# A change to a kernel

A Trainium2 kernel in raw Bass. Each change is traced through the code before it is run; then its result is given, and at the end why.

## The inputs

From the reference program:

~~~python
kernel_name = 'mk_adaln_d1_jaxref_r8_6d157e'
~~~

The reference program's inputs, by name, type and shape:

~~~text
L0_attn_x: float32 [2, 1024, 128]
L0_attn_Wk: float32 [128, 128]
L0_attn_Wq: float32 [128, 128]
L0_attn_Wv: float32 [128, 128]
L0_attn_Wo: float32 [128, 128]
L0_attn_bo: float32 [128]
L0_attn_kln_w: float32 [8]
L0_attn_kln_b: float32 [8]
L0_attn_qln_w: float32 [8]
L0_attn_qln_b: float32 [8]
L0_ffn_router_w: float32 [128, 8]
L0_ffn_w1: float32 [8, 128, 512]
L0_ffn_b1: float32 [8, 512]
L0_ffn_w2: float32 [8, 512, 128]
L0_ffn_b2: float32 [8, 128]
L0_c: float32 [2, 128]
L0_wmod: float32 [128, 768]
~~~

## The kernel

This version passes the check below. Parts that the changes do not touch are left out, as marked.

~~~python
from contextlib import ExitStack
import concourse.bass as bass
from concourse import mybir
F32 = mybir.dt.float32
BF16 = mybir.dt.bfloat16
I32 = mybir.dt.int32
U32 = mybir.dt.uint32
ALU = mybir.AluOpType
ACT = mybir.ActivationFunctionType
AX = mybir.AxisListType
P = 128
EPS = 1e-5
NEG = -1e30
FAR = 1e6
# ... lines 15 to 19 left out
def adaln_block(nc, x, Wk, Wq, Wv, Wo, bo, kln_w, kln_b, qln_w, qln_b,
                router_w, w1, b1, w2, b2, c, wmod, out):
    B, T, D = x.shape
    HD = kln_w.shape[0]
    H = D // HD
    E = router_w.shape[1]
    F = w1.shape[2]
    FC = F // P
    NT = T // P
    TT = B * NT
    CAP = B * T // E
    NS = E * CAP
    SPE = CAP // P
    NP = H // 2
    SCALE = 1.0 / float(HD) ** 0.5
    XW = D + 4
    assert D == P and HD == 8 and E == 8 and NT == 8 and T * 4 == 8 * 512
# ... lines 37 to 44 left out
    ROUNDS = ([(0, p, ALL_QUERIES, 0, NT) for p in range(NP)]
              + [(1, p, FIRST_HALF, 0, NT // 2) for p in range(NP)]
              + [(1, p, SECOND_HALF, NT // 2, NT // 2) for p in range(NP)])
    NR = len(ROUNDS)
    NU = [len(r[2]) for r in ROUNDS]
    FIRST = [sum(NU[:r]) for r in range(NR + 1)]
    WHERE = [(r, u) for r in range(NR) for u in range(NU[r])]
    TOTAL = len(WHERE)
# ... lines 53 to 59 left out
    STAGES = TT // 4
    STEPS = ["turn", "project", "modulate", "turn_h", "logits", "counts"]
    ORDER = [(0, "turn"), (1, "turn"), (0, "project"), (0, "modulate"), (0, "turn_h"), (0, "logits"),
             (0, "counts"), (1, "project"), (1, "modulate"), (1, "turn_h"), (1, "logits"), (1, "counts"),
             (2, "turn"), (2, "project"), (2, "modulate"), (2, "turn_h"), (2, "logits"), (2, "counts")]
    ORDER += [(3, step) for step in STEPS]
    ON_PE = [step for step in ORDER if step[1] != "modulate"]
    SIDE = {(0, 2): ("parts", 0), (0, 6): ("parts", 1), (1, 2): ("parts", 2), (1, 6): ("parts", 3),
            (2, 2): ("rows", 0), (3, 2): ("bias", 0), (3, 6): ("bias", 1)}
    for item, at in zip(ORDER, ((9, 0), (16, 0), (16, 1), (16, 2), (17, 2), (17, 4), (18, 0), (18, 3), (19, 0),
                                (19, 4), (19, 6), (20, 2), (20, 5), (21, 0), (21, 1), (22, 2), (22, 4), (23, 0))):
        SIDE[at] = item
# ... lines 72 to 78 stand in the diff
            return ctx.enter_context(nc.sbuf_tensor(name, shape, dt))
        def ps(name, shape):
            return ctx.enter_context(nc.psum_tensor(name, shape, F32))
        def sem(name):
            return ctx.enter_context(nc.semaphore(name))
        psS = [ps("psS0", [P, 2, 512]), ps("psS1", [P, 2, 512])]
        psO = [ps("psO0", [P, 512]), ps("psO1", [P, 512])]
        psN = ps("psN", [P, 512])
        psM = ps("psM", [P, 512])
        ident = sb("ident", [P, P])
        onesb = sb("onesb", [P, P], BF16)
        upper = sb("upper", [P, P], BF16)
        e8 = sb("e8", [HD, P])
        mask = sb("mask", [P, T])
        desc8 = sb("desc8", [P, NT, E])
        tokid = sb("tokid", [P, TT])
        zeros = sb("zeros", [P, XW * SPE])
        epsc = sb("epsc", [P, 1])
        warm = sb("warm", [P, 1])
        xt = sb("xt", [P, TT, D])
        wst = sb("wst", [P, 2, D])
        wmean = sb("wmean", [P, 2 * H])
        wcen = sb("wcen", [P, 2, D])
        wqk = sb("wqk", [P, 2, D])
        wv = sb("wv", [P, D])
        wo = sb("wo", [P, D])
        bob = sb("bob", [P, D])
        lnr = sb("lnr", [4, HD])
        lnb = sb("lnb", [1, 4, HD])
        crow = sb("crow", [B, D])
        wm = sb("wm", [P, 6 * D])
        rw = sb("rw", [P, E])
        b1r = sb("b1r", [E, F])
        cT = sb("cT", [P, B])
        silu = sb("silu", [P, 3, B])
        silub = sb("silub", [P, B, P])
        sT = sb("sT", [P, B])
# ... lines 116 to 119 left out
        modr = sb("modr", [P, B, 4, D])
        gsign = sb("gsign", [P, B, 2, D])
# ... lines 122 to 125 left out
        flag = sb("flag", [1, 1], I32)
# ... lines 127 to 129 left out
        xn = sb("xn", [P, NT, D])
        hT = sb("hT", [P, T])
# ... lines 132 to 135 left out
        qkn = sb("qkn", [P, NT, 2, D])
        qkf = sb("qkf", [P, 2, 512])
        res = sb("res", [P, 2, 512])
        parts = sb("parts", [P, 2, 3, T], BF16)
        stack = [sb(f"stack{b}", [P, 2, NP, T], BF16) for b in range(B)]
        qz = sb("qz", [P, 2, 2, T], BF16)
# ... lines 142 to 144 left out
        mparts = parts[:, :, :, :].rearrange("p a n t -> p (a n t)")[0:H, 0:3 * T].rearrange("p (n t) -> p n t", n=3)
# ... lines 146 to 151 left out
        attn = sb("attn", [P, NT, D])
        attnT = sb("attnT", [P, T])
        h2 = sb("h2", [P, NT, XW])
# ... lines 155 to 157 left out
        oh = sb("oh", [P, STAGES, 4, E], BF16)
        ohs32 = sb("ohs32", [P, 3, E])
        ohsum = sb("ohsum", [P, 3, E], BF16)
        slot = sb("slot", [P, TT], U32)
# ... lines 162 to 174 stand in the diff
        l_x = [sem(f"l_x{b}") for b in range(B)]
        l_qkv = sem("l_qkv")
        l_late = sem("l_late")
        l_ffn = sem("l_ffn")
# ... lines 179 to 207 left out
        k_st = [sem(f"k_st{b}") for b in range(B)]
# ... lines 209 to 220 left out
        q_z = sem("q_z")
        st_d = [sem(f"st_d{b}") for b in range(B)]
# ... lines 223 to 229 left out
        m_d = [sem(f"m_d{b}") for b in range(B)]
        s_mm = sem("s_mm")
        s_exp = sem("s_exp")
        s_mask = sem("s_mask")
        s_pv = sem("s_pv")
        o_cp = sem("o_cp")
        o_mm = sem("o_mm")
# ... lines 237 to 247 stand in the diff
        h_mm = sem("h_mm")
        h_a = sem("h_a")
# ... lines 250 to 263 stand in the diff
                order = (Q_PART, K_PART)[a]
                for g in range(2):
                    for n in range(TERMS):
                        if order[n] == part:
                            at = 64 * g + HD * n
                            engine.dma_start(stack[b][at:at + HD, a, :, :],
                                             parts[64 * g:64 * g + 64, a, part, :]).then_inc(placed, 16)
        @block.sync
        def _(sp):
            sp.dma_start(crow[:, :], c).then_inc(l_small, 16)
            sp.dma_start(xt[:, 0:NT, :], x[0].rearrange("(t p) d -> p t d", p=P)).then_inc(l_x[0], 16)
            for n, v in enumerate((qln_w, qln_b, kln_w, kln_b)):
                sp.dma_start(lnr[n:n + 1, :], v.rearrange("(a s) -> a s", a=1)).then_inc(l_small, 16)
            sp.dma_start(b1r[:, :], b1).then_inc(l_small, 16)
            sp.dma_start(wm[:, :], wmod).then_inc(l_wm, 16)
            for n, w in enumerate((Wq, Wk)):
                sp.dma_start(wst[:, n, :], w).then_inc(l_qkv, 16)
            sp.dma_start(wv[:, :], Wv).then_inc(l_qkv, 16)
            for n, v in enumerate((qln_w, qln_b, kln_w, kln_b)):
                sp.dma_start(lnb[:, n, :], v.rearrange("(a s) -> a s", a=1)).then_inc(l_late, 16)
            for b in range(1, B):
                sp.dma_start(xt[:, b * NT:(b + 1) * NT, :],
                             x[b].rearrange("(t p) d -> p t d", p=P)).then_inc(l_x[b], 16)
            sp.dma_start(wo[:, :], Wo).then_inc(l_late, 16)
            sp.dma_start(bob[:, :], bo.partition_broadcast(P)).then_inc(l_late, 16)
            sp.dma_start(rw[:, :], router_w).then_inc(l_late, 16)
            def stack_shift(b):
                sp.wait_ge(m_p, 3 * (b + 1))
                for g in range(2):
                    for n in range(3):
                        at = 64 * g + KM + n
                        sp.dma_start(stack[b][at:at + 1, 0, :, :],
                                     mparts[NP * g:NP * g + NP, n, :]).then_inc(m_d[b], 16)
            sp.wait_ge(k_st[0], 1)
            sp.wait_ge(q_r, 4)
            stack_part(sp, 0, 0, st_d[0])
            sp.wait_ge(q_2, 4)
# ... lines 301 to 310 stand in the diff
            sp.dma_start(b2b[:, :, :].rearrange("p e d -> p (e d)"),
                         b2.rearrange("e d -> (e d)").partition_broadcast(P)).then_inc(l_b2, 16)
            sp.wait_ge(k_st[1], 1)
            sp.wait_ge(b_3, 4)
            for part in range(3):
                stack_part(sp, 1, part, st_d[1])
            with sp.If(general != 0):
                stack_shift(1)
# ... lines 319 to 336 stand in the diff
            def link(ins):
                chain[0] += 1
                ins.then_inc(g_ch, 1)
                pool.wait_ge(g_ch, chain[0])
            def fill_stack(b):
                for a, value in enumerate((0.0, BF16_ONES)):
                    ins = nc.gpsimd.memset(stack[b][:, a, :, :].rearrange("p h t -> p (h t)").bitcast(F32), value)
                ins.then_inc(k_st[b], 1)
            link(nc.gpsimd.memset(ident[:, :], 0.0))
            nc.gpsimd.affine_select(out=ident[:, :], in_=ident[:, :], compare_op=ALU.not_equal, fill=1.0, base=0,
# ... lines 347 to 353 left out
            nc.gpsimd.memset(zeros[:, :], 0.0).then_inc(k_pool, 1)
            nc.gpsimd.memset(onesb[:, :], 1.0).then_inc(k_pool, 1)
# ... lines 356 to 359 left out
            nc.gpsimd.affine_select(out=upper[:, :], in_=onesb[:, 0:P], compare_op=ALU.is_ge, fill=0.0, base=0,
                                    pattern=[[1, P]], channel_multiplier=-1).then_inc(v_set, 1)
            link(nc.gpsimd.memset(mask[:, :], 0.0))
            nc.gpsimd.affine_select(out=mask[:, T - P:T], in_=mask[:, T - P:T], compare_op=ALU.is_ge, fill=NEG,
# ... lines 364 to 368 left out
            def third_parts():
                for n in range(4):
                    half, a = divmod(n, 2)
                    pool.wait_ge(q_2, n + 1)
                    nc.gpsimd.tensor_tensor(parts[:, a, 2, 512 * half:512 * half + 512], res[:, n % 2, :],
                                            parts[:, a, 1, 512 * half:512 * half + 512],
                                            ALU.subtract).then_inc(q_3, 1)
            def scatter(t):
                stage = t // 4
# ... lines 378 to 385 stand in the diff
                sent = 0
                for n in range(TOTAL):
                    r, u = WHERE[n]
                    if masked(n):
# ... lines 390 to 394 left out
                                ins = nc.gpsimd.affine_select(
                                    out=v, in_=v, compare_op=ALU.is_ge, fill=0.0, base=0,
                                    pattern=[[0, 2], [1, P]], channel_multiplier=-1)
                            at += count * P
# ... lines 399 to 405 stand in the diff
                return sent
            third_parts()
            pool.wait_ge(q_3, 4)
            stack_part(pool, 0, 2, st_g)
            stack_part(pool, 0, 1, st_g, sides=(1,))
            fill_stack(1)
# ... lines 412 to 426 stand in the diff
            nc.scalar.activation(silu[:, 0, :], cT[:, :], ACT.Exp, scale=-1.0).then_inc(c_exp, 1)
            def token_std(count, tiles):
                act.wait_ge(n_mv, count)
# ... lines 430 to 432 left out
            token_std(1, slice(0, NT))
            act.wait_ge(c_modc, 1)
            def router_exp(stage):
                act.wait_ge(t_l, stage + 1)
                tiles = slice(4 * (stage % 2), 4 * (stage % 2) + 4)
                nc.scalar.activation(rt[:, 1, tiles, :], rt[:, 0, tiles, :], ACT.Exp).then_inc(t_e, 1)
            def modulate(b, half, src):
# ... lines 440 to 443 left out
                nc.scalar.activation(hT[:, 512 * half:512 * half + 512], src[:, :], ACT.Identity,
                                     bias=modc[:, 0, b:b + 1], scale=modc[:, 1, b:b + 1]).then_inc(n_h, 1)
            def squares(b):
                for n in range(4):
# ... lines 448 to 450 left out
                    nc.scalar.activation(sq[:, n % 2, :], psS[n // 2][:, n % 2, :],
# ... lines 452 to 456 left out
                nc.scalar.activation(std[:, :], var[:, :, :].rearrange("p a c -> p (a c)"), ACT.Sqrt,
                                     bias=epsc[:, :], scale=1.0 / HD).then_inc(q_std, 1)
            def copy_v(b, src):
                for n in range(2):
                    act.wait_ge(v_mm, 2 * b + n + 1)
                    t0 = b * NT + 4 * n
                    nc.scalar.activation(v9[:, t0:t0 + 4, :, 0:HD],
                                         src[n][:, :].rearrange("p (t h s) -> p t h s", t=4, h=H),
                                         ACT.Copy).then_inc(v_cp, 1)
            def second(n):
                half, a = divmod(n, 2)
                act.wait_ge(q_r, n + 1)
                nc.scalar.activation(parts[:, a, 1, 512 * half:512 * half + 512], res[:, n % 2, :],
                                     ACT.Copy).then_inc(q_2, 1)
            for half in range(2):
                modulate(0, half, (psN, psM)[half])
            token_std(2, slice(0, NT))
            squares(0)
            copy_v(0, psO)
            for n in range(4):
# ... lines 477 to 480 left out
                nc.scalar.activation(qkf[:, n % 2, :], (psN, psM)[n % 2][:, :], ACT.Identity,
                                     bias=lncol[:, 2 * a + 1:2 * a + 2],
                                     scale=lncol[:, 2 * a:2 * a + 1]).then_inc(q_f, 1)
                if n >= 1:
                    second(n - 1)
                if n == 3:
                    modulate(1, 0, psO[0])
            second(3)
            modulate(1, 1, psO[1])
# ... lines 490 to 492 left out
            copy_v(1, (psN, psM))
            act.wait_ge(c_mr, 1)
            for b in range(B):
                ins = nc.scalar.activation(modr[:, b, :, :].rearrange("p a d -> p (a d)"), psO[b][:, :], ACT.Copy)
            ins.then_inc(c_mc, 1)
            for n in range(TOTAL):
                w = width(n)
                act.wait_ge(s_mm, n + 1)
                if n >= NPB:
                    act.wait_ge(s_pv, n - NPB + 1)
                nc.scalar.activation(pbuf[n % NPB][:, :, 0:w], psS[n % 2][:, :, 0:w], ACT.Exp).then_inc(s_exp, 1)
                if WHERE[n] in ROUTER_EXP:
                    router_exp(ROUTER_EXP[WHERE[n]])
            act.wait_ge(a_ch, 1)
            nc.scalar.activation(warm[:, :], epsc[:, :], ACT.Sqrt).then_inc(a_ch, 1)
            token_std(3, slice(4, NT))
# ... lines 509 to 529 stand in the diff
            V = nc.vector
            def link(ins):
                chain[0] += 1
                ins.then_inc(v_ch, 1)
                dve.wait_ge(v_ch, chain[0])
            def rsqrt(v, scale, a, y, t, r):
                link(V.tensor_scalar(a, v, scale, EPS, ALU.mult, ALU.add))
                link(V.tensor_scalar(t.bitcast(I32), a.bitcast(I32), 1, None, ALU.arith_shift_right))
                link(V.tensor_scalar(y.bitcast(I32), t.bitcast(I32), -1.0, float(0x5f3759df), ALU.mult, ALU.add))
                for i in range(3):
                    link(V.tensor_tensor(t, y, y, ALU.mult))
                    link(V.scalar_tensor_tensor(out=t, in0=a, scalar=-0.5, in1=t, op0=ALU.mult, op1=ALU.mult))
                    link(V.scalar_tensor_tensor(out=(r if i == 2 else y), in0=t, scalar=1.5, in1=y,
                                                op0=ALU.add, op1=ALU.mult))
# ... lines 544 to 558 left out
            def normalised(b, half):
                for t in range(4 * half, 4 * half + 4):
                    ins = V.tensor_scalar(xn[:, t, :], xt[:, b * NT + t, :], mv[:, t, 0:1], nw[:, 3, t:t + 1],
                                          ALU.subtract, ALU.mult)
# ... lines 563 to 567 left out
            V.tensor_copy(cT[:, :], psM[:, 0:B]).then_inc(c_cp, 1)
            V.tensor_copy(lnT[:, :], psM[0:HD, 4:8])
            V.tensor_copy(b1c[:, :, :].rearrange("p c e -> p (c e)"), psM[:, 32:32 + FC * E]).then_inc(c_cp, 1)
# ... lines 571 to 575 left out
            V.tensor_tensor(sT[:, :], cT[:, :], silu[:, 2, :], ALU.mult).then_inc(c_silu, 1)
# ... lines 577 to 583 left out
            V.tensor_copy(lncol[:, 2:4], psM[:, 74:76]).then_inc(c_modc, 1)
# ... lines 585 to 599 left out
            def sums(b):
                for n in range(4):
                    dve.wait_ge(q_sq, 4 * b + n + 1)
                    V.tensor_reduce(var[:, n, :].rearrange("p (c h) -> p c h", h=NP),
                                    sq[:, n % 2, :].rearrange("p (c s h) -> p c h s", s=HD, h=NP),
                                    AX.X, ALU.add).then_inc(q_var, 1)
                dve.wait_ge(q_std, b + 1)
                link(V.reciprocal(rstd[:, :], std[:, :]))
            def scaled(n, src):
                V.tensor_tensor(
                    qkn[:, 2 * n:2 * n + 2, :, :].rearrange("p t a (g s h) -> p (t a g) s h", g=2, s=HD),
                    src.rearrange("p (c s h) -> p c s h", s=HD, h=NP),
                    rstd[:, 64 * n:64 * n + 64].rearrange("p (c o h) -> p c o h", o=1, h=NP).to_broadcast(
                        [P, 8, HD, NP]), ALU.mult).then_inc(q_n, 1)
# ... lines 614 to 642 left out
            V.tensor_reduce(bsum[:, 2:4], bprod[:, 4:6, :], AX.X, ALU.add).then_inc(c_bs, 1)
# ... lines 644 to 660 left out
            V.tensor_scalar(flag[:, :], bsum[:, 6:7], 1.0, None, ALU.add).then_inc(c_fl, 1)
            def split(n):
# ... lines 663 to 669 left out
                V.tensor_scalar(qkf[:, n % 2, :], psM[:, :], lncol[:, 2 * a:2 * a + 1],
                                lncol[:, 2 * a + 1:2 * a + 2], ALU.mult, ALU.add).then_inc(b_v, 1)
# ... lines 672 to 706 left out
            def lay_q(r):
# ... lines 708 to 713 left out
                if r >= 2:
                    dve.wait_ge(s_mm, FIRST[r - 1])
                cols = slice(t0 * P, (t0 + count) * P)
                V.tensor_copy(qz[0:64, r % 2, 0, cols], stack[b][0:64, 0, p, cols])
                V.tensor_copy(qz[64:128, r % 2, 1, cols], stack[b][64:128, 0, p, cols]).then_inc(q_z, 1)
# ... lines 719 to 723 left out
            def maxima(b):
# ... lines 725 to 741 left out
                for half in range(2):
# ... lines 743 to 749 left out
                    V.tensor_scalar(negm[:, 512 * half:512 * half + 512],
                                    (psN, psM)[half][0:H, :], -1.0, None, ALU.mult).then_inc(m_cp, 1)
# ... lines 752 to 761 left out
            def copy_sums(r):
# ... lines 763 to 767 left out
                V.tensor_copy(ots[:, r % 2, cols], psO[r % 2][:, cols]).then_inc(o_cp, 1)
            def divide(r):
# ... lines 770 to 778 left out
                V.tensor_tensor(attn[:, tiles, 2 * HD * p:2 * HD * (p + 1)].rearrange("p t (g s) -> p t g s", g=2),
                                v[:, :, :, 0:HD],
                                rl[:, r % 2, tiles, :].rearrange("p t (g o) -> p t g o", o=1).to_broadcast(
                                    [P, count, 2, HD]), ALU.mult).then_inc(o_n, 1)
            def router(stage, step):
# ... lines 784 to 788 left out
                if step != "modulate":
                    dve.wait_ge(t_pe, ON_PE.index((stage, step)) + 1)
                if step in ("turn", "turn_h"):
                    V.tensor_copy(attnT[:, P * h0:P * h0 + 512], psM[:, :]).then_inc(t_v, 1)
                if step == "project":
                    xs = xt[:, t0:t0 + 4, :].rearrange("p t d -> p (t d)")
                    V.tensor_tensor(xs, xs, psM[:, :], ALU.add).then_inc(t_v, 1)
                    dve.wait_ge(t_v, index + 1)
                    tile_stats(lambda t: xt[:, t0 + t - h0, :], range(h0, h0 + 4))
                    if stage == STAGES - 1:
# ... lines 799 to 801 left out
                if step == "modulate":
                    if stage >= 2:
                        dve.wait_ge(d_d[stage - 2], 16 * 4)
                    for t in range(4):
                        ins = V.scalar_tensor_tensor(out=h2[:, h0 + t, 0:D], in0=xt[:, t0 + t, :],
                                                     scalar=mv[:, h0 + t, 0:1], in1=modr[:, b, 2, :],
                                                     op0=ALU.subtract, op1=ALU.mult)
                    link(ins)
                    for t in range(h0, h0 + 4):
                        V.scalar_tensor_tensor(out=h2[:, t, 0:D], in0=h2[:, t, 0:D], scalar=nw[:, 3, t:t + 1],
                                               in1=modr[:, b, 1, :], op0=ALU.mult, op1=ALU.add)
                    link(V.memset(h2[:, tiles, D:XW], 0.0))
                    V.tensor_scalar(h2[:, tiles, D], tokid[:, t0:t0 + 4], 1.0, None, ALU.add).then_inc(t_v, 1)
                if step == "logits":
                    lg = psM[:, 0:4 * E].rearrange("p (t e) -> p t e", e=E)
                    link(V.tensor_reduce(ro[:, 0, tiles], lg, AX.X, ALU.max))
                    V.tensor_tensor(rt[:, 0, tiles, :], lg,
                                    ro[:, 0, tiles].rearrange("p (t o) -> p t o", o=1).to_broadcast([P, 4, E]),
                                    ALU.subtract).then_inc(t_l, 1)
                    dve.wait_ge(t_l, stage + 1)
                    link(V.scalar_tensor_tensor(out=rt[:, 2, tiles, :], in0=rt[:, 0, tiles, :], scalar=0.0,
                                                in1=desc8[:, tiles, :], op0=ALU.is_ge, op1=ALU.mult))
                    link(V.tensor_reduce(ro[:, 1, tiles], rt[:, 2, tiles, :], AX.X, ALU.max))
                    V.tensor_tensor(oh[:, stage, :, :], desc8[:, tiles, :],
                                    ro[:, 1, tiles].rearrange("p (t o) -> p t o", o=1).to_broadcast([P, 4, E]),
                                    ALU.is_equal).then_inc(t_v, 1)
                    if stage + 1 < STAGES:
                        dve.wait_ge(t_v, index + 1)
                        link(V.tensor_reduce(ohs32[:, stage, :], oh[:, stage, :, :].rearrange("p t e -> p e t"),
                                             AX.X, ALU.add))
# ... lines 832 to 838 stand in the diff
                    link(V.tensor_reduce(ro[:, 2, tiles], rt[:, 1, tiles, :], AX.X, ALU.add))
                    V.reciprocal(ro[:, 3, tiles], ro[:, 2, tiles])
                    link(V.tensor_tensor(rt[:, 3, tiles, :], cnt, oh[:, stage, :, :], ALU.mult))
                    link(V.tensor_reduce(ro[:, 4, tiles], rt[:, 3, tiles, :], AX.X, ALU.add))
                    link(V.tensor_scalar(ro[:, 5, tiles], ro[:, 4, tiles], float(CAP), None, ALU.is_le))
                    V.tensor_copy(h2[:, tiles, D + 1 + b], ro[:, 3, tiles])
                    link(V.scalar_tensor_tensor(out=ro[:, 6, tiles], in0=ro[:, 1, tiles], scalar=-float(CAP),
                                                in1=ro[:, 4, tiles], op0=ALU.mult, op1=ALU.add))
                    link(V.scalar_tensor_tensor(out=ro[:, 7, tiles], in0=ro[:, 5, tiles], scalar=-FAR,
                                                in1=ro[:, 6, tiles], op0=ALU.mult, op1=ALU.add))
# ... lines 849 to 855 stand in the diff
            lay_q(1)
            def side(r, units):
                for u in units:
                    kind, k = SIDE.get((r, u), (None, 0))
                    if kind == "parts":
                        split(k)
                    elif kind == "rows":
                        mod_rows()
                    elif kind == "bias":
                        add_bias(k)
                    elif kind is not None:
                        router(kind, k)
            for r in range(NR):
# ... lines 869 to 876 left out
                if r == NP - 1:
                    with dve.If(general != 0):
                        maxima(1)
                    lay_q(NP)
                if not short and r != NP - 2 and r + 2 < NR:
                    lay_q(r + 2)
                copy_sums(r)
# ... lines 884 to 931 stand in the diff
            pe.wait_ge(k_pool, K_POOL)
            pe.wait_ge(l_small, 96)
            T_.transpose(psM[:, 0:B], crow[:, :], ident[0:B, 0:B])
            T_.transpose(psM[0:HD, 4:8], lnr[:, :], ident[0:4, 0:4])
            for f in range(FC):
                ins = T_.transpose(psM[:, 32 + E * f:32 + E * f + E],
                                   b1r[:, :].rearrange("e (p c) -> e c p", c=FC)[:, f, :], ident[0:E, 0:E])
# ... lines 939 to 942 left out
            for a in range(2):
                T_.matmul(psM[:, 64 + B * a:64 + B * a + B], wm[:, D * a:D * a + D], sT[:, :], start=True, stop=True)
            T_.matmul(psM[:, 72:76], e8[:, :], lnT[:, :], start=True, stop=True).then_inc(c_mod, 1)
            pe.wait_ge(n_xn, 1)
            for t in range(4):
                ins = T_.transpose(psN[:, P * t:P * t + P], xn[:, t, :], ident[:, :])
# ... lines 949 to 951 left out
            for t in range(4):
                ins = T_.transpose(psM[:, P * t:P * t + P], xn[:, 4 + t, :], ident[:, :])
            ins.then_inc(n_T, 1)
            def project_qk(dst, t0):
                for t in range(2):
                    at = (t0 + t) * P
                    ins = T_.matmul(dst[:, 256 * t:256 * t + 256], hT[:, at:at + P],
                                    wqk[:, :, :].rearrange("p a d -> p (a d)"), start=True, stop=True)
                return ins
            def project_v(dst, t0):
                for t in range(4):
                    at = (t0 + t) * P
                    ins = T_.matmul(dst[:, P * t:P * t + P], hT[:, at:at + P], wv[:, :], start=True, stop=True)
                return ins
            def transpose_qk(dst, half, a):
# ... lines 967 to 970 left out
            for half in range(2):
                pe.wait_ge(n_h, half + 1)
                for n in range(2 * half, 2 * half + 2):
                    project_qk(psS[n // 2][:, n % 2, :], 2 * n).then_inc(q_mm, 1)
            for half in range(2):
                project_v(psO[half], 4 * half).then_inc(v_mm, 1)
            for n in range(4):
# ... lines 978 to 983 left out
                transpose_qk((psN, psM)[n % 2], half, a).then_inc(q_T, 1)
# ... lines 985 to 991 left out
            for half in range(2):
                pe.wait_ge(n_h, 3 + half)
                for n in range(2 * half, 2 * half + 2):
                    project_qk(psS[n // 2][:, n % 2, :], 2 * n).then_inc(q_mm, 1)
            for half in range(2):
                pe.wait_ge(q_f, 3 + half)
                project_v((psN, psM)[half], 4 * half).then_inc(v_mm, 1)
# ... lines 999 to 1002 left out
            def transpose_parts(n):
# ... lines 1004 to 1009 left out
                transpose_qk(psM, half, a).then_inc(b_pe, 1)
# ... lines 1011 to 1044 left out
            def scores(n):
# ... lines 1046 to 1051 left out
                if u == 0:
                    pe.wait_ge(q_z, r + 1)
# ... lines 1054 to 1060 left out
                ins.then_inc(s_mm, 1)
            def values(n):
# ... lines 1063 to 1074 left out
                for j, i0, cnt in units[u]:
                    for par in range(2):
# ... lines 1077 to 1080 left out
                        for g in range(2):
# ... lines 1082 to 1084 left out
                            dst = psO[r % 2][r0:r0 + HD + 1, tiles[0] // 2 * P:(tiles[0] // 2 + k) * P]
# ... lines 1086 to 1091 left out
            def to_tokens(n):
# ... lines 1093 to 1098 left out
                for i in range(t0 // 2, (t0 + count) // 2):
                    ins = T_.transpose(psN[:, P * i:P * i + P], ots[:, n % 2, P * i:P * i + P], ident[:, :])
                ins.then_inc(o_mm, 1)
            def router(stage, step):
                if step == "modulate":
                    return
                b = stage // 2
                h0 = 4 * (stage % 2)
                index = ORDER.index((stage, step))
# ... lines 1108 to 1111 left out
                if step in ("turn", "turn_h"):
                    src = attn if step == "turn" else h2
                    if step == "turn":
                        pe.wait_ge(o_n, (NP, NP, 2 * NP, 3 * NP)[stage])
                    for t in range(4):
                        ins = T_.transpose(psM[:, P * t:P * t + P], src[:, h0 + t, 0:D], ident[:, :])
                if step == "project":
                    pe.wait_ge(c_modc, 2)
                    for t in range(4):
                        at = (h0 + t) * P
                        ins = T_.matmul(psM[:, P * t:P * t + P], attnT[:, at:at + P], wog[:, b, :],
                                        start=True, stop=True)
                if step == "logits":
                    for t in range(4):
                        at = (h0 + t) * P
                        ins = T_.matmul(psM[:, E * t:E * t + E], h2T[:, at:at + P], rw[:, :],
                                        start=True, stop=True)
                if step == "counts":
                    pe.wait_ge(v_set, 2)
                    counts = psM[:, 64:64 + 4 * E]
# ... lines 1132 to 1137 stand in the diff
                    for t in range(3):
# ... lines 1139 to 1147 stand in the diff
            scores(1)
            for n in range(-1, TOTAL):
                if n + 3 == FIRST[NP]:
                    with pe.If(general != 0):
                        maxima(1)
                if 2 <= n + 3 < TOTAL:
# ... lines 1154 to 1158 left out
                kind, k = SIDE.get((r, u), (None, 0))
                if kind == "parts":
                    transpose_parts(k)
                elif kind not in (None, "rows", "bias"):
                    router(kind, k)
                if r and u == TOKEN_UNIT[NU[r]]:
                    to_tokens(r - 1)
# ... lines 1166 to 1215 stand in the diff
def kernel(**inputs):
    import numpy as _np
    import concourse.bacc as _bacc
    from concourse import mybir as _mybir
# ... lines 1220 to 1222 left out
    for name in _INS:
        a = _np.ascontiguousarray(inputs[name])
        arrays[f"in_{name}"] = a
        args.append(nc.dram_tensor(f"in_{name}", a.shape, _mybir.dt.from_np(a.dtype), kind="ExternalInput").ap())
    shape = inputs["L0_attn_x"].shape
    args.append(nc.dram_tensor("out_0", shape, _mybir.dt.float32, kind="ExternalOutput").ap())
# ... lines 1229 to 1231 left out
~~~

## The check

Each version is built for the chip and then run in the instruction-level simulator with its race detector on. The run must end, and the outputs must be finite and agree with the reference within bounds. A version can fail by a data race, a semaphore race, a deadlock, NaN or inf, wrong values, a read of memory that it has not written, or a refusal by the build. The simulator fills memory that was never written with NaN and refuses most reads of bytes that still belong to an earlier tile.

## Change 1, to the kernel above

~~~diff
--- before.py
+++ after.py
@@ -72,7 +72,12 @@
     assert B == 2 and NT == 8 and STAGES == 4 and len(set(SIDE)) == len(SIDE)
     ROUTER_EXP = {(18, 1): 0, (20, 3): 1, (23, 1): 2}
     SCATTERS = {18: 3, 19: 1, 20: 3, 21: 1, 23: 4}
+    UNITS = [(half, e) for half in range(SPE) for e in range(E)]
+    GROUP = E // 2
+    NY = 4
+    assert SPE == 2
     xs_dram = nc.dram_tensor("dispatched", [NS, XW], F32, kind="Internal").ap()
+    xl_dram = nc.dram_tensor("dispatched_last", [NS, XW], F32, kind="Internal").ap()
     out_rows = out.rearrange("b t d -> (b t) d")
     with ExitStack() as ctx:
         def sb(name, shape, dt=F32):
@@ -162,13 +167,17 @@
         w12 = stack[0][:, :, :, :].rearrange("p a h t -> p (a h t)").bitcast(F32)
         w1s = w12[:, 0:E * F].rearrange("p (e f) -> p e f", e=E)
         w2s = w12[:, E * F:2 * E * F].rearrange("p (e f) -> p e f", e=E)
-        xe = sb("xe", [P, E, SPE, XW])
-        back = sb("back", [P, E, SPE], U32)
-        none = sb("none", [P, E, SPE])
-        xeT = sb("xeT", [P, 2, CAP])
-        hid = qkn[:, :, :, :].rearrange("p t a d -> p (t a d)").rearrange("p (b f c) -> p b f c", b=2, f=FC)
-        ye = sb("ye", [P, 2, SPE, D])
-        yw = gsign
+        xe = sb("xe", [P, SPE, E, XW])
+        xl = stack[1][:, :, :, :].rearrange("p a h t -> p (a h t)").bitcast(F32)[:, 0:SPE * E * XW].rearrange(
+            "p (s e w) -> p s e w", s=SPE, e=E)
+        back = sb("back", [P, SPE, E], U32)
+        none = sb("none", [P, SPE, E])
+        few = sb("few", [1, 2, E])
+        late = sb("late", [1, 1], I32)
+        xeT = sb("xeT", [P, 2, P])
+        hid = qkn[:, :, :, :].rearrange("p t a d -> p (t a d)")[:, 0:2 * FC * P].rearrange("p (b f c) -> p b f c", b=2, f=FC)
+        ye = sb("ye", [P, NY, D])
+        yw = gsign[:, :, :, :].rearrange("p b i d -> p (b i) d")
         b2b = xn
         l_small = sem("l_small")
         l_wm = sem("l_wm")
@@ -237,11 +246,15 @@
         o_n = sem("o_n")
         t_pe = sem("t_pe")
         t_v = sem("t_v")
+        t_s = sem("t_s")
         t_l = sem("t_l")
         t_e = sem("t_e")
         z_d = sem("z_d")
         d_d = [sem(f"d_d{r}") for r in range(STAGES)]
-        x_d = [sem(f"x_d{i}") for i in range(E)]
+        x_d = [sem(f"x_d{i}") for i in range(2 * SPE)]
+        x_l = [sem(f"x_l{i}") for i in range(2 * SPE)]
+        x_s = [sem(f"x_s{i}") for i in range(SPE)]
+        c_f2 = sem("c_f2")
         x_i = sem("x_i")
         x_T = sem("x_T")
         x_cp = sem("x_cp")
@@ -250,14 +263,14 @@
         h_v = sem("h_v")
         y_mm = sem("y_mm")
         y_cp = sem("y_cp")
-        y_d = [sem(f"y_d{i}") for i in range(2)]
+        y_d = [sem(f"y_d{i}") for i in range(NY)]
         w_a = sem("w_a")
         f_o = sem("f_o")
         K_POOL = 4
         block = ctx.enter_context(nc.Block())
-        def read_flag(engine):
-            register = engine.alloc_register("general")
-            engine.reg_load(register, flag[0:1, 0:1])
+        def read_flag(engine, word, name):
+            register = engine.alloc_register(name)
+            engine.reg_load(register, word[0:1, 0:1])
             return engine.snap(register)
         def stack_part(engine, b, part, placed, sides=(0, 1)):
             for a in sides:
@@ -301,10 +314,11 @@
             stack_part(sp, 0, 1, st_d[0], sides=(0,))
             sp.wait_ge(k_pool, K_POOL)
             for e in range(E):
-                sp.dma_start(xs_dram[e * CAP:(e + 1) * CAP, :].rearrange("(p t) w -> p (t w)", p=P),
-                             zeros[:, :]).then_inc(z_d, 16)
+                for rows in (xs_dram, xl_dram):
+                    sp.dma_start(rows[e * CAP:(e + 1) * CAP, :].rearrange("(p t) w -> p (t w)", p=P),
+                                 zeros[:, :]).then_inc(z_d, 16)
             sp.wait_ge(c_fl, 1)
-            general = read_flag(sp)
+            general = read_flag(sp, flag, "general")
             with sp.If(general != 0):
                 stack_shift(0)
             sp.wait_ge(n_T, 4)
@@ -319,18 +333,34 @@
             sp.wait_ge(s_mm, FIRST[NP])
             sp.dma_start(w1s[:, :, :], w1.rearrange("e d f -> d e f")).then_inc(l_ffn, 16)
             sp.dma_start(w2s[:, :, :], w2.rearrange("e (p c) d -> p e (c d)", c=FC)).then_inc(l_ffn, 16)
-            for r in range(STAGES):
+            def write_result(r):
                 sp.wait_ge(t_v, ORDER.index((r, "project")) + 1)
                 b, t0 = divmod(4 * r, NT)
                 sp.dma_start(out[b].rearrange("(t p) d -> p t d", p=P)[:, t0:t0 + 4, :],
                              xt[:, 4 * r:4 * r + 4, :]).then_inc(f_o, 16)
-            for r in range(STAGES):
+            def read_rows(rows, into, half, done):
+                for g in range(2):
+                    experts = slice(GROUP * g, GROUP * (g + 1))
+                    sp.dma_start(into[:, half, experts, :], rows.rearrange(
+                        "(e s p) w -> p s e w", s=SPE, p=P)[:, half, experts, :]).then_inc(done[2 * half + g], 16)
+            for r in range(STAGES - 1):
+                write_result(r)
+            for r in range(STAGES - 1):
                 sp.wait_ge(d_d[r], 16 * 4)
-            for e in range(E):
-                sp.dma_start(xe[:, e, :, :], xs_dram[e * CAP:(e + 1) * CAP, :].rearrange(
-                    "(t p) w -> p t w", p=P)).then_inc(x_d[e], 16)
-            for i in range(2):
-                sp.wait_ge(y_d[i], 16 * SPE * E // 2)
+            for half in range(SPE):
+                read_rows(xs_dram, xe, half, x_d)
+            sp.wait_ge(s_mm, TOTAL)
+            sp.wait_ge(q_z, NR)
+            sp.wait_ge(c_f2, 1)
+            wait_for_last = read_flag(sp, late, "late")
+            write_result(STAGES - 1)
+            with sp.If(wait_for_last != 0):
+                sp.wait_ge(d_d[STAGES - 1], 16 * 4)
+                read_rows(xl_dram, xl, 0, x_l)
+            sp.wait_ge(d_d[STAGES - 1], 16 * 4)
+            read_rows(xl_dram, xl, 1, x_l)
+            for i in range(NY):
+                sp.wait_ge(y_d[i], 16 * len(UNITS) // NY)
         @block.gpsimd
         def _(pool):
             chain = [0]
@@ -378,8 +408,8 @@
                 if t % 4 == 0:
                     pool.wait_ge(t_v, ORDER.index((stage, "counts")) + 1)
                 nc.gpsimd.indirect_dma_start(
-                    out=xs_dram[:, :], out_offset=bass.IndirectOffsetOnAxis(
-                        ap=slot[:, t:t + 1], axis=0),
+                    out=(xl_dram if stage == STAGES - 1 else xs_dram)[:, :],
+                    out_offset=bass.IndirectOffsetOnAxis(ap=slot[:, t:t + 1], axis=0),
                     in_=h2[:, t % NT, :], in_offset=None, bounds_check=NS - 1,
                     oob_is_err=False).then_inc(d_d[stage], 16)
             def mask_units():
@@ -399,7 +429,7 @@
                         ins.then_inc(s_mask, 1)
                     if u == NU[r] - 1 and r in SCATTERS:
                         if sent == 0:
-                            pool.wait_ge(z_d, 16 * E)
+                            pool.wait_ge(z_d, 16 * 2 * E)
                         for t in range(sent, sent + SCATTERS[r]):
                             scatter(t)
                         sent += SCATTERS[r]
@@ -412,15 +442,14 @@
             for t in range(mask_units(), TT):
                 scatter(t)
             pool.wait_ge(f_o, 16 * STAGES)
-            for e in range(E):
-                pool.wait_ge(x_i, e + 1)
-                pool.wait_ge(y_cp, e + 1)
-                for t in range(SPE):
-                    nc.gpsimd.indirect_dma_start(
-                        out=out_rows, out_offset=bass.IndirectOffsetOnAxis(
-                            ap=back[:, e, t:t + 1], axis=0),
-                        in_=ye[:, e % 2, t, :], in_offset=None, bounds_check=B * T - 1,
-                        oob_is_err=False, compute_op=ALU.add).then_inc(y_d[e % 2], 16)
+            for n, (half, e) in enumerate(UNITS):
+                pool.wait_ge(x_i, n // GROUP + 1)
+                pool.wait_ge(y_cp, n + 1)
+                nc.gpsimd.indirect_dma_start(
+                    out=out_rows, out_offset=bass.IndirectOffsetOnAxis(
+                        ap=back[:, half, e:e + 1], axis=0),
+                    in_=ye[:, n % NY, :], in_offset=None, bounds_check=B * T - 1,
+                    oob_is_err=False, compute_op=ALU.add).then_inc(y_d[n % NY], 16)
         @block.scalar
         def _(act):
             act.wait_ge(c_cp, 1)
@@ -509,21 +538,19 @@
             act.wait_ge(a_ch, 2)
             nc.scalar.activation(warm[:, :], epsc[:, :], ACT.Exp).then_inc(a_ch, 1)
             router_exp(STAGES - 1)
-            for e in range(E):
-                act.wait_ge(h_mm, 2 * e + 1)
-                if e >= 2:
-                    act.wait_ge(y_mm, e - 1)
+            for n, (half, e) in enumerate(UNITS):
+                act.wait_ge(x_i, n // GROUP + 1)
+                if n >= NY:
+                    act.wait_ge(y_cp, n - NY + 1)
+                nc.scalar.activation(yw[:, n % NY, :], modr[:, 0, 3, :], ACT.Copy,
+                                     scale=xe[:, half, e, D + 1:D + 2]).then_inc(w_a, 1)
+                act.wait_ge(h_mm, 2 * n + 1)
+                if n >= 2:
+                    act.wait_ge(y_mm, n - 1)
                 for f in range(2):
-                    ins = nc.scalar.activation(hid[:, e % 2, f, :],
-                                               psS[e % 2][:, 0, CAP * f:CAP * f + CAP], ACT.Relu,
+                    ins = nc.scalar.activation(hid[:, n % 2, f, :], psS[n % 2][:, 0, P * f:P * f + P], ACT.Relu,
                                                bias=b1c[:, f, e:e + 1])
                 ins.then_inc(h_a, 1)
-                if e >= 2:
-                    act.wait_ge(y_cp, e - 1)
-                for t in range(SPE):
-                    ins = nc.scalar.activation(yw[:, e % 2, t, :], modr[:, 0, 3, :], ACT.Copy,
-                                               scale=xe[:, e, t, D + 1:D + 2])
-                ins.then_inc(w_a, 1)
         @block.vector
         def _(dve):
             chain = [0]
@@ -832,7 +859,12 @@
                         if stage:
                             link(V.tensor_tensor(ohs32[:, stage, :], ohs32[:, stage, :], ohs32[:, stage - 1, :],
                                                  ALU.add))
-                        link(V.tensor_copy(ohsum[:, stage, :], ohs32[:, stage, :]))
+                        V.tensor_copy(ohsum[:, stage, :], ohs32[:, stage, :]).then_inc(t_s, 1)
+                if step == "counts" and stage == STAGES - 2:
+                    link(V.tensor_scalar(few[:, 0, :], psM[0:1, 128:128 + E], -1.0, None, ALU.mult))
+                    link(V.tensor_reduce(few[:, 1, 0:1], few[:, 0, :], AX.X, ALU.max))
+                    link(V.tensor_scalar(few[:, 1, 1:2], few[:, 1, 0:1], -float(P), -1.0, ALU.is_le, ALU.mult))
+                    V.tensor_scalar(late[:, :], few[:, 1, 1:2], 1.0, None, ALU.add).then_inc(c_f2, 1)
                 if step == "counts":
                     dve.wait_ge(t_e, stage + 1)
                     cnt = psM[:, 64:64 + 4 * E].rearrange("p (t e) -> p t e", e=E)
@@ -849,7 +881,7 @@
                     V.tensor_scalar(slot[:, t0:t0 + 4], ro[:, 7, tiles], FAR + E * CAP - 1, None,
                                     ALU.add).then_inc(t_v, 1)
             dve.wait_ge(c_fl, 1)
-            general = read_flag(dve)
+            general = read_flag(dve, flag, "general")
             with dve.If(general != 0):
                 maxima(0)
             lay_q(0)
@@ -884,48 +916,64 @@
             divide(NR - 1)
             for step in STEPS:
                 router(STAGES - 1, step)
-            def take(e):
-                dve.wait_ge(x_d[e], 16)
-                link(V.tensor_scalar(none[:, e, :], xe[:, e, :, D], 0.0, FAR, ALU.is_le, ALU.mult))
-                V.scalar_tensor_tensor(out=back[:, e, :], in0=xe[:, e, :, D], scalar=-1.0, in1=none[:, e, :],
-                                       op0=ALU.add, op1=ALU.max).then_inc(x_i, 1)
-                dve.wait_ge(x_T, e + 1)
-                if e >= 2:
-                    dve.wait_ge(h_mm, 2 * (e - 1))
-                V.tensor_copy(xeT[:, e % 2, :], psO[e % 2][:, 0:CAP]).then_inc(x_cp, 1)
-            def finish(e):
-                dve.wait_ge(y_mm, e + 1)
-                if e == 0:
+            def add_last(group):
+                half, g = divmod(group, 2)
+                experts = slice(GROUP * g, GROUP * (g + 1))
+                dve.wait_ge(x_l[group], 16)
+                V.tensor_tensor(xe[:, half, experts, :], xe[:, half, experts, :], xl[:, half, experts, :],
+                                ALU.add).then_inc(x_s[half], 1)
+                dve.wait_ge(x_s[half], g + 1)
+            def number(group):
+                half, g = divmod(group, 2)
+                experts = slice(GROUP * g, GROUP * (g + 1))
+                dve.wait_ge(x_d[group], 16)
+                if half == 1:
+                    add_last(group)
+                link(V.tensor_scalar(none[:, half, experts], xe[:, half, experts, D], 0.0, FAR, ALU.is_le, ALU.mult))
+                V.scalar_tensor_tensor(out=back[:, half, experts], in0=xe[:, half, experts, D], scalar=-1.0,
+                                       in1=none[:, half, experts], op0=ALU.add, op1=ALU.max).then_inc(x_i, 1)
+            def take(n):
+                if n % GROUP == 0:
+                    number(n // GROUP)
+                dve.wait_ge(x_T, n + 1)
+                if n >= 2:
+                    dve.wait_ge(h_mm, 2 * (n - 1))
+                V.tensor_copy(xeT[:, n % 2, :], psO[n % 2][:, 0:P]).then_inc(x_cp, 1)
+            def finish(n):
+                half, e = UNITS[n]
+                dve.wait_ge(y_mm, n + 1)
+                if n == 0:
                     dve.wait_ge(l_b2, 16)
-                if e >= 2:
-                    dve.wait_ge(y_d[e % 2], 16 * SPE * (e // 2))
-                link(V.tensor_tensor(ye[:, e % 2, :, :],
-                                     (psN, psM)[e % 2][:, 0:SPE * D].rearrange("p (t d) -> p t d", t=SPE),
-                                     b2b[:, e:e + 1, :].to_broadcast([P, SPE, D]), ALU.add))
-                V.tensor_tensor(ye[:, e % 2, :, :], ye[:, e % 2, :, :], yw[:, e % 2, :, :],
-                                ALU.mult).then_inc(y_cp, 1)
-            def factors(e):
-                dve.wait_ge(w_a, e + 1)
-                for t in range(SPE):
-                    ins = V.scalar_tensor_tensor(out=yw[:, e % 2, t, :], in0=modr[:, 1, 3, :],
-                                                 scalar=xe[:, e, t, D + 2:D + 3], in1=yw[:, e % 2, t, :],
-                                                 op0=ALU.mult, op1=ALU.add)
-                link(ins)
+                if n >= NY:
+                    dve.wait_ge(y_d[n % NY], 16 * (n // NY))
+                link(V.tensor_tensor(ye[:, n % NY, :], (psN, psM)[n % 2][:, 0:D], b2b[:, e, :], ALU.add))
+                V.tensor_tensor(ye[:, n % NY, :], ye[:, n % NY, :], yw[:, n % NY, :], ALU.mult).then_inc(y_cp, 1)
+            def factor(n):
+                half, e = UNITS[n]
+                dve.wait_ge(w_a, n + 1)
+                link(V.scalar_tensor_tensor(out=yw[:, n % NY, :], in0=modr[:, 1, 3, :],
+                                            scalar=xe[:, half, e, D + 2:D + 3], in1=yw[:, n % NY, :],
+                                            op0=ALU.mult, op1=ALU.add))
+            wait_for_last = read_flag(dve, late, "late")
+            with dve.If(wait_for_last != 0):
+                for group in range(2):
+                    dve.wait_ge(x_d[group], 16)
+                    add_last(group)
             take(0)
-            for e in range(E):
-                if e + 1 < E:
-                    take(e + 1)
-                dve.wait_ge(h_mm, 2 * e + 2)
-                if e >= 2:
-                    dve.wait_ge(y_mm, e - 1)
+            for n, (half, e) in enumerate(UNITS):
+                if n + 1 < len(UNITS):
+                    take(n + 1)
+                dve.wait_ge(h_mm, 2 * n + 2)
+                if n >= 2:
+                    dve.wait_ge(y_mm, n - 1)
                 for f in range(2, 4):
-                    ins = V.tensor_scalar(hid[:, e % 2, f, :], psS[e % 2][:, 1, CAP * (f - 2):CAP * (f - 1)],
+                    ins = V.tensor_scalar(hid[:, n % 2, f, :], psS[n % 2][:, 1, P * (f - 2):P * (f - 1)],
                                           b1c[:, f, e:e + 1], 0.0, ALU.add, ALU.max)
                 ins.then_inc(h_v, 1)
-                factors(e)
-                if e >= 1:
-                    finish(e - 1)
-            finish(E - 1)
+                factor(n)
+                if n >= 1:
+                    finish(n - 1)
+            finish(len(UNITS) - 1)
         @block.tensor
         def _(pe):
             T_ = nc.tensor
@@ -1132,6 +1180,7 @@
                     T_.matmul(counts, upper[:, :], oh[:, stage, :, :].rearrange("p t e -> p (t e)"),
                               start=True, stop=False, skip_group_check=True)
                     if stage:
+                        pe.wait_ge(t_s, stage)
                         T_.matmul(counts, onesb[:, :],
                                   ohsum[:, stage - 1:stage, :].to_broadcast([P, 4, E]),
                                   start=False, stop=False, skip_group_check=True)
@@ -1139,9 +1188,12 @@
                         ins = T_.matmul(psM[:, 64 + E * (t + 1):64 + 4 * E], onesb[:, :],
                                         oh[:, stage, t:t + 1, :].to_broadcast([P, 3 - t, E]), start=False,
                                         stop=t == 2, skip_group_check=True)
+                    if stage == STAGES - 2:
+                        pe.wait_ge(t_s, stage + 1)
+                        ins = T_.matmul(psM[:, 128:128 + E], onesb[:, :], ohsum[:, stage, :], start=True, stop=True)
                 ins.then_inc(t_pe, 1)
             pe.wait_ge(c_fl, 1)
-            general = read_flag(pe)
+            general = read_flag(pe, flag, "general")
             with pe.If(general != 0):
                 maxima(0)
             scores(0)
@@ -1166,50 +1218,49 @@
             to_tokens(NR - 1)
             for step in STEPS:
                 router(STAGES - 1, step)
-            def rows_T(e):
-                pe.wait_ge(x_d[e], 16)
-                if e < 2:
+            def rows_T(n):
+                half, e = UNITS[n]
+                pe.wait_ge(x_i, n // GROUP + 1)
+                if n < 2:
                     pe.wait_ge(o_cp, NR)
                 else:
-                    pe.wait_ge(x_cp, e - 1)
-                for t in range(SPE):
-                    ins = T_.transpose(psO[e % 2][:, P * t:P * t + P], xe[:, e, t, 0:D], ident[:, :])
-                ins.then_inc(x_T, 1)
-            def hidden(e):
-                pe.wait_ge(x_cp, e + 1)
-                if e < 2:
+                    pe.wait_ge(x_cp, n - 1)
+                T_.transpose(psO[n % 2][:, 0:P], xe[:, half, e, 0:D], ident[:, :]).then_inc(x_T, 1)
+            def hidden(n):
+                e = UNITS[n][1]
+                pe.wait_ge(x_cp, n + 1)
+                if n < 2:
                     pe.wait_ge(s_exp, TOTAL)
                 else:
-                    pe.wait_ge(h_a, e - 1)
-                    pe.wait_ge(h_v, e - 1)
+                    pe.wait_ge(h_a, n - 1)
+                    pe.wait_ge(h_v, n - 1)
                 w1v = w1s[:, e, :].rearrange("d (p c) -> d c p", c=FC)
                 for f in range(FC):
-                    ins = T_.matmul(psS[e % 2][:, f // 2, CAP * (f % 2):CAP * (f % 2) + CAP], w1v[:, f, :],
-                                    xeT[:, e % 2, :], start=True, stop=True)
+                    ins = T_.matmul(psS[n % 2][:, f // 2, P * (f % 2):P * (f % 2) + P], w1v[:, f, :], xeT[:, n % 2, :],
+                                    start=True, stop=True)
                     if f % 2:
                         ins.then_inc(h_mm, 1)
-            def outputs(e):
-                pe.wait_ge(h_a, e + 1)
-                pe.wait_ge(h_v, e + 1)
-                if e < 2:
+            def outputs(n):
+                e = UNITS[n][1]
+                pe.wait_ge(h_a, n + 1)
+                pe.wait_ge(h_v, n + 1)
+                if n < 2:
                     pe.wait_ge(t_v, len(ORDER))
                 else:
-                    pe.wait_ge(y_cp, e - 1)
-                dst = (psN, psM)[e % 2]
-                for t in range(SPE):
-                    for f in range(FC):
-                        ins = T_.matmul(dst[:, D * t:D * t + D], hid[:, e % 2, f, P * t:P * t + P],
-                                        w2s[:, e, D * f:D * f + D], start=(f == 0), stop=(f == FC - 1))
+                    pe.wait_ge(y_cp, n - 1)
+                for f in range(FC):
+                    ins = T_.matmul((psN, psM)[n % 2][:, 0:D], hid[:, n % 2, f, :], w2s[:, e, D * f:D * f + D],
+                                    start=(f == 0), stop=(f == FC - 1))
                 ins.then_inc(y_mm, 1)
             rows_T(0)
             pe.wait_ge(l_ffn, 32)
-            for e in range(E):
-                if e + 1 < E:
-                    rows_T(e + 1)
-                hidden(e)
-                if e >= 1:
-                    outputs(e - 1)
-            outputs(E - 1)
+            for n in range(len(UNITS)):
+                if n + 1 < len(UNITS):
+                    rows_T(n + 1)
+                hidden(n)
+                if n >= 1:
+                    outputs(n - 1)
+            outputs(len(UNITS) - 1)
 _INS = ["L0_attn_x", "L0_attn_Wk", "L0_attn_Wq", "L0_attn_Wv", "L0_attn_Wo", "L0_attn_bo", "L0_attn_kln_w",
         "L0_attn_kln_b", "L0_attn_qln_w", "L0_attn_qln_b", "L0_ffn_router_w", "L0_ffn_w1", "L0_ffn_b1",
         "L0_ffn_w2", "L0_ffn_b2", "L0_c", "L0_wmod"]
~~~

### Trace

1. The hunks in order.
- Constants: `UNITS` (16 pairs of half and expert), `GROUP` = 4, `NY` = 4, a second DRAM table `xl_dram`.
- Buffers: `xe`, `back`, `none` become half-major; `xl` aliases `stack[1]`; `few`, `late` are new; `xeT`, `hid` shrink; `ye`, `yw` have 4 slots.
- Semaphores: `t_s`, `x_l[4]`, `x_s[2]`, `c_f2` new; `x_d` has 4, `y_d` has 4.
- `read_flag` takes a word and a name.
- Sync: zeroes both tables (`z_d`); reads `xs_dram` after stages 0 to 2; reads `late`; reads `xl_dram`.
- Pool: stage 3 scatters to `xl_dram`; `z_d` wait doubled; one accumulating scatter per unit.
- Scalar: `yw` first, then `hid`, per unit.
- Vector router: `ohsum` copy increments `t_s` without `link`; stage 2 computes `late` from `psM[0:1, 128:136]`.
- Vector tail: `add_last`, `number`, `take`, `finish`, `factor`, an `If` on `late`.
- Tensor router: waits on `t_s`, a new matmul into `psM[:, 128:136]`.
- Tensor tail: per unit, waiting on `x_i`.

2. Sizes. B = 2, T = 1024, CAP = 256, SPE = 2, XW = 132, NP = 8, NR = 24, STAGES = 4. `xl` needs 2·8·132 = 2112 words; `stack[1]` holds 2·8·1024 bf16 = 8192 words. `hid` is 2·4·128 = 1024 of the 2048 words of `qkn`. `yw` is [P, 4, D], equal to NY slots. `ye` keeps 512 words and `xeT` halves, so SBUF does not grow noticeably.

3. Counts. `z_d`: 16 DMAs give 256, and pool waits `16 * 2 * E` = 256. `y_d[i]`: 4 DMAs each, final wait `16 * 16 // 4` = 64. `SCATTERS` sums to 12, so tiles 12 to 15 are stage 3 and `d_d[3]` reaches 64. `x_d[k]` and `x_l[k]` each get one DMA. `x_s[half]` gets two increments, each awaited at `g + 1`. All agree.

4. Does the removed `link` leave `ohsum` unordered? `t_s` counts 1, 2, 3 at the logits of stages 0, 1, 2. Tensor at counts of stage 1 waits 1, stage 2 waits 2 and then 3, stage 3 waits 3. Each value is the copy that the matmul reads. In `ORDER`, (2, "logits") at (22, 4) precedes (2, "counts") at (23, 0), so 3 is reachable. The next vector access of `ohs32[:, stage]` is a read.

5. The new matmul has `start=True` in the bank of `counts`. The Trainium skill, "PSUM — Partial Sum Buffer", states that such a matmul clears the written-bits and not the data, and that matmuls complete in program order. It follows the last accumulation into columns 64 to 96, and the next counts group opens with `start=True`. Vector reads both ranges after `dve.wait_ge(t_pe, ...)`, and `t_pe` now rides on the new matmul. The counts are intact.

6. Value of `late`. Columns 128 to 136 hold tokens per expert over stages 0 to 2. `few[:,1,0]` = −min; `is_le -128` times −1 plus 1 gives 0 when every expert has 128 tokens, else 1. With 0, stage 3 tokens have slot index 128 or more, which is s = 1 in `"(e s p) w"`, so half 0 needs no `xl`. `ohsum` is bf16 per partition with values up to 12, exact. Rows are filled in one table and zero in the other, so `xe + xl` merges them. The values hold for either branch.

7. The readers of `late`. The write is `V.tensor_scalar(late[:, :], ...).then_inc(c_f2, 1)`, with no `link`. Sync has `sp.wait_ge(c_f2, 1)` before `read_flag(sp, late, "late")`. Vector has `wait_for_last = read_flag(dve, late, "late")` with no wait on `c_f2`, whereas the read of `flag` is preceded by `dve.wait_ge(c_fl, 1)`. Is the load ordered another way? The instructions after the write in the same step include `link(V.tensor_reduce(ro[:, 2, tiles], ...))` and further links, and then comes all of stage 3; each link makes the vector sequencer wait for a later vector instruction to complete. The same PSUM page calls the VectorE queue strict FIFO, and the Trainium skill, "VectorE: DVE Perf Modes", reports that one intervening DVE op removes a stale same-engine read. The passing tail relies on this order too: `V.reciprocal(ro[:, 3, tiles], ...)` carries no increment and is read three links later. The links on later instructions close the question.

8. `xl` overwrites `stack[1]`. Its readers are `lay_q` (`q_z`), the score matmuls (`s_mm`) and possibly `maxima(1)`. Sync waits `s_mm >= TOTAL` and `q_z >= NR` before either `read_rows(xl_dram, ...)`, plus `d_d[3] >= 64`. `maxima(1)` runs before round 8 on both engines. The bodies of `scores` and `maxima` are partly left out. The zeroing of `xl_dram` precedes its scatter through the `z_d` wait, and the read follows `d_d[3]`.

9. Deadlock on sync? The early reads need `d_d[0..2]`; tiles 8 to 11 are sent at round 23 after `t_v` of (2, "counts"). Then `write_result(3)` needs (3, "project"), which does not depend on sync. Pool scatters stage 3, then waits `f_o >= 64`, which `write_result(3)` completes before the `If`. Vector stage 3 "modulate" waits `d_d[1]`, met earlier. No cycle appears.

10. Unit loop by hand. n = 0: `take(0)` runs `number(0)` (`x_i` = 1), tensor `rows_T(0)` gives `x_T` = 1, `take(1)` follows, scalar writes `yw[0]`, `hidden(0)` gives `h_mm` = 2. n = 3: tensor `rows_T(4)` waits `x_i >= 2` before `hidden(3)`; vector `take(4)` at its trip 3 runs `number(1)` first, needing only trip 2, which needs `h_mm >= 6`, `y_mm >= 2`, both from tensor trip 2. n = 7: `number(2)` needs `x_l[2]`, sent unconditionally. n = 15: `finish(15)` waits `y_d[3] >= 48`.

11. Slot reuse. `yw[n % 4]`: scalar waits `y_cp >= n - 3`, the read by `finish(n - 4)`. At n = 4 scalar waits `y_cp >= 1`, given at vector trip 1. `ye`: `y_d >= 16 * (n // 4)`, and only one DMA per semaphore is in flight. `hid`: `y_mm >= n - 1` on both engines. `psS` bank 0 goes to scalar after `h_mm >= 2n + 1`, bank 1 to vector. `psN`/`psM` reuse waits `y_cp >= n - 1`. `psO` reuse waits `x_cp >= n - 1`. The first `yw` write waits `x_i >= 1`, after vector finished every earlier step; the readers of `gsign` are left out.

12. The `xe` readers on scalar and tensor all wait on `x_i`, which follows `x_d`, and `add_last` waits on `x_s` before `number` reads. The accumulating scatters hit distinct token rows, empty rows get index FAR and fall to `bounds_check`; up to four are in flight where two slots were before.

13. No certain fault was found. The riskiest new access is the register load of `late` on vector, closed by the `link` waits that follow the write; a detector that does not carry that order to a register load would report a data race. Next is the `xl` alias, closed by `sp.wait_ge(s_mm, TOTAL)` and `sp.wait_ge(q_z, NR)`. The forecast is a pass.

Verdict before the run: it passes the check (chance of passing: 66 in 100).

### Result

The version passed the check.

## Why change 1 passed

A near version failed with a data race:

~~~text
PsumBankConflict: PSUM bank conflict (core 0): Activation READ(psS0) and the earlier PE WRITE(psS0) both use PSUM bank 0, partitions 0-31, and nothing orders them: the earlier instruction is PE instruction #1333 and engine Activation is only synchronized with PE instructions through #1331.
Prior Instruction I-5809 :  PE Matmult out=[dt.float32@psS0_set+384:[[1024, 128], [1, 128]]] in=[dt.float32@xeT_set:[[256, 128], [1, 128]], dt.float32@stack0_set+3:[[8192, 128], [4, 128]]] start_tensor_calc=True stop_tensor_calc=True tile_size=(128, 128) tile_position=(0, 0)  update:S[h_mm]++1
[cut]
~~~

From that version to this one:

~~~diff
--- before.py
+++ after.py
@@ -968,5 +968,5 @@
                     dve.wait_ge(y_mm, n - 1)
                 for f in range(2, 4):
-                    ins = V.tensor_scalar(hid[:, n % 2, f, :], psS[n % 2][:, 0, P * f:P * f + P],
+                    ins = V.tensor_scalar(hid[:, n % 2, f, :], psS[n % 2][:, 1, P * (f - 2):P * (f - 1)],
                                           b1c[:, f, e:e + 1], 0.0, ALU.add, ALU.max)
                 ins.then_inc(h_v, 1)
@@ -1237,5 +1237,5 @@
                 w1v = w1s[:, e, :].rearrange("d (p c) -> d c p", c=FC)
                 for f in range(FC):
-                    ins = T_.matmul(psS[n % 2][:, 0, P * f:P * f + P], w1v[:, f, :], xeT[:, n % 2, :],
+                    ins = T_.matmul(psS[n % 2][:, f // 2, P * (f % 2):P * (f % 2) + P], w1v[:, f, :], xeT[:, n % 2, :],
                                     start=True, stop=True)
                     if f % 2:
~~~

The change halves each expert pass to 128 columns, so the four hidden blocks would fit one bank of 512 fp32 values. The passing version still spreads them over two: `psS[n % 2][:, f // 2, P * (f % 2):P * (f % 2) + P]` puts f = 0, 1 in the first bank and f = 2, 3 in the second. Scalar starts at `act.wait_ge(h_mm, 2 * n + 1)`, after f = 1 only, and reads the first bank; vector waits for `2 * n + 2` and reads the second.

The near version wrote `psS[n % 2][:, 0, P * f:P * f + P]`. Its message names I-5809, the f = 3 matmul at `psS0_set+384` (3·128), PE #1333, while Activation is synchronized through #1331, two instructions earlier, likely the f = 1 matmul. Activation read columns 0 to 256 of that bank.

The rule comes from the Trainium skill, "PSUM — Partial Sum Buffer": two engines on one bank and quadrant collide even at disjoint columns, with status 1004 and wrong reads on trn2. By that rule the scalar and vector reads of one bank would also collide (not run). The kernel before the change was protected by the same `f // 2` index.

The trace in hindsight. Step 11 decided it: "`psS` bank 0 goes to scalar after `h_mm >= 2n + 1`, bank 1 to vector". It gave this one line and did not quote the `f // 2` index; step 13 ranked the load of `late` and the `xl` alias as riskier.



The run settles, for the simulator's schedule and inputs, the doubt of step 7 on the vector load of `late` without a wait on `c_f2`, and the alias of step 8. It does not show which branch of `wait_for_last` ran, and settles nothing about the chip. Steps 8 and 11 rested on left-out lines: `scores`, `maxima` and the readers of `gsign`.

To carry over. When a change narrows matmul outputs so that several fit one PSUM bank, check that each reader's waits cover every earlier matmul into the bank and quadrant it reads, and that two reading engines keep to different banks or quadrants or are ordered, for example by a semaphore.
